# A change to a kernel

A Trainium2 kernel in raw Bass. Each change is traced through the code before it is run; then its result is given, and at the end why.

## The inputs

From the reference program:

~~~python
kernel_name = 'mk_adj_ffn_d2_adj_256_6cd0a5'
~~~

The reference program's inputs, by name, type and shape:

~~~text
x: float32 [4096, 256]
adj: float32 [4096, 4096]
L0_gnn_W: float32 [256, 256]
L0_gnn_B: float32 [256]
L0_ffn_W_in: float32 [256, 1160]
L0_ffn_conv_w: float32 [640, 4]
L0_ffn_conv_b: float32 [640]
L0_ffn_dt_bias: float32 [8]
L0_ffn_A_log: float32 [8]
L0_ffn_D: float32 [8]
L0_ffn_norm_w: float32 [512]
L0_ffn_W_out: float32 [512, 256]
L0_ffn_W_lin: float32 [256, 256]
L0_ffn_b_lin: float32 [256]
L1_gnn_gcn_w: float32 [256, 256]
L1_gnn_gcn_b: float32 [256]
L1_gnn_ln_g: float32 [256]
L1_gnn_ln_b: float32 [256]
L1_gnn_w_in: float32 [256, 1024]
L1_gnn_conv_w: float32 [512, 4]
L1_gnn_conv_b: float32 [512]
L1_gnn_w_xp: float32 [512, 48]
L1_gnn_w_dt: float32 [16, 512]
L1_gnn_b_dt: float32 [512]
L1_gnn_A_log: float32 [512, 16]
L1_gnn_D_skip: float32 [512]
L1_gnn_w_out: float32 [512, 256]
L1_ffn_Wr: float32 [256, 8]
L1_ffn_br: float32 [8]
L1_ffn_W1: float32 [8, 256, 512]
L1_ffn_b1: float32 [8, 512]
L1_ffn_W2: float32 [8, 512, 256]
L1_ffn_b2: float32 [8, 256]
L1_ffn_gamma: float32 [256]
L1_ffn_beta: float32 [256]
~~~

## The kernel

This version passes the check below. Parts that the changes do not touch are left out, as marked.

~~~python
import numpy as np
import concourse.bass as bass
from concourse import mybir
from contextlib import ExitStack
F32 = mybir.dt.float32
F32R = mybir.dt.float32r
U32 = mybir.dt.uint32
ALU = mybir.AluOpType
ACT = mybir.ActivationFunctionType
AX = mybir.AxisListType
N, D, TB = 4096, 256, 512
NB = N // TB
NJ = N // 128
NW = 5
AA, NSA, NPA, SHA, BA = 1500.0, 70, 56, 0.95, 0.3
SIDE, PRE, AHEAD, BAND = 0.95, 56, 500.0, 0.2
LAG = 5
EA, EB, ES = 3000.0, 0.0, 2000.0
EPS = 1e-5
TINY = 1e-18
LNEXP = "natural_log_exp_and_others"
TANH = "exp_and_others"
GELU = "gelu_and_others"
COLS = {}
_at = 0
for _name, _n in (("cw0", 24), ("cb0", 6), ("cw1", 16), ("cb1", 4), ("D0", 4), ("nw", 4), ("blin", 2), ("gcnb", 2),
                  ("lng", 2), ("lnb", 2), ("bdt", 4), ("A1", 64), ("D1", 4), ("gamma", 2), ("beta", 2)):
    COLS[_name] = (_at, _n)
    _at += _n
NCOL = _at
HALVED = COLS["D0"][0]
NROW = 256 + 32 + 8
class Line:
    def __init__(self, sem, times):
        self.sem, self.count, self.ops, self.times, self.clock, self.last = sem, 0, [], times, 0.0, 0.0
    def guess(self, after, cost, mark, late=0.0):
        start = max([self.clock] + [self.times.get((id(s), v), 0.0) for s, v in after])
        self.clock = start + cost
        self.times["now"] = max(self.times.get("now", 0.0), self.clock + late)
        if mark is not None:
            self.times[(id(mark[0]), mark[1])] = self.clock + late
    def __call__(self, fn, *after, signal=True, cost=200.0):
        after = list(flat(after))
        self.ops.append((after, fn, self.sem if signal else None, 1))
        self.count += signal
        mark = (self.sem, self.count) if signal else None
        self.guess(after, cost, mark)
        return mark
    def dma(self, lane, out, in_, *after, **kw):
        lane.count += 16
        after = list(flat(after))
        self.ops.append((after, lambda e: e.dma_start(out, in_, **kw), lane.sem, 16))
        self.guess(after, 60.0, (lane.sem, lane.count), 2500.0 + size(out) / 1.5)
        return (lane.sem, lane.count)
    def play(self, engine):
        seen = {}
        for after, fn, sem, step in self.ops:
            for s, value in after:
                if seen.get(id(s), 0) < value:
                    seen[id(s)] = value
                    engine.wait_ge(s, value)
            ins = fn(engine)
            if sem is not None:
                ins.then_inc(sem, step)
def tuple_of(tok):
    return None if tok is None else (id(tok[0]), tok[1])
def size(ap):
    n = 1
    for d in list(ap.shape)[1:]:
        n *= d
    return n
def weave(*parts):
    live = [[0.0, line, ease, g] for g, line, ease in parts]
    while live:
        part = min(live, key=lambda p: max(p[0], p[1].clock) - p[2])
        times = part[1].times
        times["now"] = 0.0
        got = next(part[3], "end")
        if isinstance(got, str):
            live.remove(part)
        else:
            part[0] = times["now"] if got is None else got
def pace(pe, other, ahead, *parts, fill=None, band=0.2, n_fill=65):
    live = [[g, 0, n, share] for g, n, share in parts]
    filled = 0
    while live:
        part = min(live, key=lambda p: p[1] * p[3] / p[2])
        if fill and (pe.clock < other() - ahead or filled / n_fill < part[1] * part[3] / part[2] - band):
            filled += 1
            if isinstance(next(fill, "end"), str):
                fill = None
            continue
        part[1] += 1
        if isinstance(next(part[0], "end"), str):
            if 1: print("STEPS", part[0].__name__, part[1:], filled, (pe.clock - other()))
            live.remove(part)
    if fill:
        run(fill)
def run(gen):
    for _ in gen:
        pass
def steps(gen, n):
    for _ in range(n):
        got = next(gen, "end")
        if isinstance(got, str):
            return
        yield got
class Lane:
    def __init__(self, sem):
        self.sem, self.count = sem, 0
def flat(after):
    for a in after:
        if a is None:
            continue
        if isinstance(a, list):
            yield from flat(a)
        else:
            yield a
class Slot:
    def __init__(self, buf):
        self.buf, self.free = buf, []
class Ring:
    def __init__(self, bufs):
        self.slots, self.at = [Slot(b) for b in bufs], 0
    def take(self):
        s = self.slots[self.at % len(self.slots)]
        self.at += 1
        assert s.free is not None, "the slot has no reader yet"
        over, s.free = s.free, None
        return s, over
def build(nc, t):
    with ExitStack() as ctx:
        def sem(name):
            return ctx.enter_context(nc.semaphore(name))
        def sb(c, name, shape, dt=F32):
            return c.enter_context(nc.sbuf_tensor(name, shape, dt))
        times = {}
        PE, DVE, SCA, POOL, SP = (Line(sem(n), times) for n in ("s_pe", "s_dve", "s_act", "s_pool", "s_sp"))
        lanes = {}
        def lane(name):
            if name not in lanes:
                lanes[name] = Lane(sem("d_" + name))
            return lanes[name]
        def mm(out, lhsT, rhs, start, stop, *after, signal=False, skip=False):
            return PE(lambda e: e.matmul(out, lhsT, rhs, start=start, stop=stop, skip_group_check=skip),
                      *after, signal=signal, cost=max(64, size(out)) * 1.667 + 4)
        def tr(out, in_, ident, *after, signal=False):
            return PE(lambda e: e.transpose(out, in_, ident), *after, signal=signal, cost=109)
        table = [None]
        def act(out, in_, func, *after, scale=1.0, bias=0.0, accum=None):
            need = {ACT.Ln: LNEXP, ACT.Exp: LNEXP, ACT.Tanh: TANH, ACT.Gelu: GELU}.get(func)
            if func == ACT.Exp and table[0] == TANH:
                need = TANH
            if need is not None and table[0] != need:
                table[0] = need
                SCA(lambda e: e.preload_act_table_set(need), signal=False, cost=1283)
            if accum is None:
                return SCA(lambda e: e.activation(out, in_, func, bias=bias, scale=scale), *after,
                           cost=size(out) / 1.2 + 120)
            return SCA(lambda e: e.activation(out, in_, func, bias=bias, scale=scale, accum_out=accum), *after,
                       cost=size(out) / 1.2 + 250)
        def split(x, hi, lo, *after, by=None):
            if by is None:
                a = DVE(lambda e: e.tensor_copy(hi, x), *after, cost=size(hi) * 0.6 + 130)
            else:
                a = act(hi, x, ACT.Identity, *after)
            return tt(DVE, lo, x, hi.bitcast(F32), ALU.subtract, a, *after)
        def mm3(out, w, x, start, stop, *after, signal=False):
            (wh, wl), (xh, xl) = w, x
            for i, (a, b) in enumerate(((wl, xh), (wh, xh), (wh, xl))):
                tok = PE(lambda e, a=a, b=b, i=i: e.matmul(out, a, b, start=start and i == 0, stop=stop and i == 2),
                         *after, signal=signal and i == 2, cost=size(out) / 2.4 + 3)
            return tok
        def tt(line, out, a, b, op, *after):
            return line(lambda e: e.tensor_tensor(out, a, b, op), *after,
                        cost=size(out) * (2.2 if line is POOL else 1.04) + 130)
        def ts(line, out, a, s1, s2, op0, op1, *after):
            if op1 is None:
                return line(lambda e: e.tensor_scalar(out, a, s1, None, op0), *after, cost=size(out) * 0.6 + 130)
            return line(lambda e: e.tensor_scalar(out, a, s1, s2, op0, op1), *after, cost=size(out) * 0.6 + 130)
        def stt(out, a, s, b, op0, op1, *after):
            return DVE(lambda e: e.scalar_tensor_tensor(out, a, s, b, op0, op1), *after, cost=size(out) * 1.04 + 130)
        def barrier():
            now = [(l.sem, l.count) for l in (PE, DVE, SCA, POOL) if l.count]
            now += [(l.sem, l.count) for l in lanes.values() if not l.sem in raw_sems]
            return now
        P = [ctx.enter_context(nc.psum_tensor(f"ps{i}", [128, 512], F32)) for i in range(8)]
        consts = sb(ctx, "consts", [128, 5, 128])
        ident, tri, trig, avg, one = (consts[:, i, :] for i in range(5))
        cols = sb(ctx, "cols", [128, NCOL])
        raw = [sb(ctx, f"raw{i}", [128, 2, TB]) for i in range(4)]
        msg = sb(ctx, "msg", [128, NJ, D])
        def col(name, i=0, n=1):
            a = COLS[name][0] + i
            return cols[:, a:a + n]
        c_tok = SP.dma(lane("consts"), consts[:, :, :], t["consts"])
        k_tok = SP.dma(lane("cols"), cols[:, :], t["cols"])
        k_tok = ts(DVE, cols[:, 0:HALVED], cols[:, 0:HALVED], 0.5, None, ALU.mult, None, k_tok)
        NCH = NB * NJ // 2
        raw_tok = {}
        raw_lanes = [lane(f"raw{i}") for i in range(4)]
        raw_sems = [l.sem for l in raw_lanes]
        def load_raw(g, *after):
            if g >= 2 * NCH:
                return
            ib, q = divmod(g % NCH, NJ // 2)
            raw_tok[g] = SP.dma(raw_lanes[g % 4], raw[g % 4][:, :, :], t["adjT"][ib, :, 2 * q:2 * q + 2, :], *after)
        def layer_norm(take, x, xc, sq, r, x_tok, free):
            m, over = take()
            for k in range(2):
                tok = mm(m.buf[:, :], avg, x[:, k, :], k == 0, k == 1, over, x_tok, c_tok, signal=k == 1)
            sub = tt(DVE, xc[:, :, :], x[:, :, :], m.buf[:, None, :].broadcast_to([128, 2, TB]), ALU.subtract, tok, free)
            m.free = [sub]
            yield
            s = act(sq[:, :, :], xc[:, :, :], ACT.Square, sub, free)
            yield
            v, over = take()
            for k in range(2):
                tok = mm(v.buf[:, :], avg, sq[:, k, :], k == 0, k == 1, over, s, signal=k == 1)
            yield
            l = act(r[:, :], v.buf[:, :], ACT.Ln, tok, free, bias=EPS)
            v.free = [l]
            l = act(r[:, :], r[:, :], ACT.Exp, l, scale=-0.5)
            yield
            done[0] = tt(DVE, xc[:, :, :], xc[:, :, :], r[:, None, :].broadcast_to([128, 2, TB]), ALU.mult, l)
        done = [None]
        def layer_norm_fine(take, x, xc, sq, r, x_tok, free):
            m, over = take()
            for k in range(2):
                tok = mm(m.buf[:, :], avg, x[:, k, :], k == 0, k == 1, over, x_tok, c_tok, signal=k == 1)
                yield
            sub = tt(DVE, xc[:, :, :], x[:, :, :], m.buf[:, None, :].broadcast_to([128, 2, TB]), ALU.subtract, tok, free)
            m.free = [sub]
            yield
            s = act(sq[:, :, :], xc[:, :, :], ACT.Square, sub, free)
            yield
            v, over = take()
            for k in range(2):
                tok = mm(v.buf[:, :], avg, sq[:, k, :], k == 0, k == 1, over, s, signal=k == 1)
                yield
            l = act(r[:, :], v.buf[:, :], ACT.Ln, tok, free, bias=EPS)
            v.free = [l]
            l = act(r[:, :], r[:, :], ACT.Exp, l, scale=-0.5)
            yield
            done[0] = tt(DVE, xc[:, :, :], xc[:, :, :], r[:, None, :].broadcast_to([128, 2, TB]), ALU.mult, l)
        cA = ExitStack()
        wgt = [sb(cA, f"wgt{i}", [128, 2, TB]) for i in range(NW)]
        W0 = sb(cA, "W0", [128, 2, D])
        Win = sb(cA, "Win", [128, 2, 1160])
        Wc = sb(cA, "Wc", [128, 4, D])
        rows = sb(cA, "rows", [128, NROW])
        Bbc, dtb, Abc = rows[:, 0:256], rows[:, 256:288], rows[:, 288:296]
        diagD = sb(cA, "diagD", [128, 4, 128])
        xbs = [sb(cA, f"xb{i}", [128, 2, TB]) for i in range(2)]
        xb = xbs[0]
        xc = sb(cA, "xc", [128, 2, TB])
        sq = sb(cA, "sq", [128, 2, TB])
        rr = sb(cA, "rr", [128, TB])
        xbc = sb(cA, "xbc", [128, 6, TB + 3])
        ccs = [sb(cA, f"cc{i}", [128, 6, TB]) for i in range(2)]
        cc = ccs[0]
        th = sb(cA, "th", [128, 2, TB])
        zs = [sb(cA, f"z{i}", [128, 4, TB]) for i in range(2)]
        sms = [sb(cA, f"sm{i}", [128, 4, 32]) for i in range(2)]
        ecd = sb(cA, "ecd", [128, 3, 4, 8])
        ms = sb(cA, "ms", [128, 4])
        rms = sb(cA, "rms", [128, 4])
        rdA = sb(cA, "rdA", [128, 8, 128])
        E = [sb(cA, f"E{i}", [128, 8, 128]) for i in range(2)]
# ... lines 270 to 272 left out
        cbms = [sb(cA, "cbm", [128, 128])] * 2
        tmp = sb(cA, "tmp", [128, 512])
        Y2 = sb(cA, "Y2", [128, 4, 512])
        YT = sb(cA, "YT", [128, 4, TB])
        h0 = sb(cA, "hs0", [64, 512])
        hd = sb(cA, "hd", [64, 512])
        w0_tok = POOL.dma(lane("W0"), W0[:, :, :], t["W0"])
        rows_tok = POOL.dma(lane("rows"), rows[:, :], t["rows"].broadcast_to([128, NROW]))
        win_tok = POOL.dma(lane("Win"), Win[:, :, :], t["Win"])
        wout_tok = POOL.dma(lane("Wout"), Y2[:, :, :], t["WoutT"])
        wlin_tok = POOL.dma(lane("Wlin"), YT[:, 0:2, 0:256], t["Wlin"])
        early = [SCA.dma(lane("xa"), xb[:, :, :], t["xT"][:, :, 0:TB]),
                 SCA.dma(lane("xb"), cc[:, 0:2, :], t["xT"][:, :, TB:2 * TB])]
        for g in range(4):
            load_raw(g)
        ring = Ring(P[2:8])
        take = ring.take
        a_tok = act(Abc, Abc, ACT.Exp, rows_tok)
        a_tok = ts(DVE, Abc, Abc, -1.0, None, ALU.mult, None, a_tok)
        win_tok = ts(DVE, Win[:, :, 0:512], Win[:, :, 0:512], 0.5, None, ALU.mult, None, win_tok)
        for m in range(4):
            dd_tok = ts(DVE, diagD[:, m, :], ident, col("D0", m), None, ALU.mult, None, c_tok, k_tok)
        woutT = Y2[:, 0:2, :]
        for m in range(4):
            b, over = take()
            for k in range(2):
                tok = mm(b.buf[:, 0:256], woutT[:, k, m * 128:(m + 1) * 128], YT[:, k, 0:256], k == 0, k == 1,
                         over, wout_tok, wlin_tok, signal=k == 1)
            wc_tok = ts(DVE, Wc[:, m, :], b.buf[:, 0:256], col("nw", m), None, ALU.mult, None, tok, k_tok)
            b.free = [wc_tok]
        zero_tok = [POOL(lambda e: e.memset(xbc[:, :, 0:3], 0.0)), POOL(lambda e: e.memset(h0[:, :], 0.0))]
        raw_read = {}
        w_tok = {}
# ... lines 306 to 324 left out
        def product_a(ib):
# ... lines 326 to 328 left out
            for q in range(NJ // 2):
# ... lines 330 to 332 left out
                for l in range(2):
                    j = 2 * q + l
                    for d in range(2):
                        tok = mm(P[d][:, :], msg[:, j, d * 128:(d + 1) * 128], wgt[g % NW][:, l, :], j == 0, j == NJ - 1,
                                 w_tok[g], msg1_tok[j], P_free[d] if j == 0 else None,
                                 signal=(l == 1 and d == 1) or j == NJ - 1)
                        if j == NJ - 1:
                            P_tok[d] = tok
# ... lines 341 to 349 left out
        x_free = []
        def messages_0(ib, xb, xc, sq, rr, ln):
            x_tok = early[ib] if ib < 2 else SP.dma(lane("x" + ln), xb[:, :, :], t["xT"][:, :, ib * TB:(ib + 1) * TB],
                                                    bufs.get(ln))
            yield from layer_norm(take, xb, xc, sq, rr, x_tok, bufs.get(ln))
            xn = done[0]
            yield
            last = []
            for s in range(4):
                b, over = take()
                for k in range(2):
                    tok = mm(b.buf[:, 0:256], xc[:, k, s * 128:(s + 1) * 128], W0[:, k, :], k == 0, k == 1,
                             over, xn, w0_tok, signal=k == 1)
                msg1_tok[4 * ib + s] = tt(DVE, msg[:, 4 * ib + s, :], b.buf[:, 0:256], Bbc, ALU.add, tok, rows_tok)
                b.free = [msg1_tok[4 * ib + s]]
                last = [tok]
# ... lines 366 to 370 left out
        for pair in range(NB // 2):
            weave((messages_0(2 * pair, xb, xc, sq, rr, "a"), PE, EA), (messages_0(2 * pair + 1, *second, "b"), PE, EA),
                  *([(steps(p, 16), PE, 0.0)] if pair else []))
        run(p)
        h_tok, h_read = zero_tok, []
        x2_tok, msg2_tok = {}, {}
        halo_tok = zero_tok
        free = {("xb", 0): bufs["a"], "xc": bufs["a"], ("cc", 0): bufs["b"], "th": bufs["b"]}
        x1_tok, pre_tok = {}, {}
        def evac_a(ib):
            p = ib % 2
            a = POOL.dma(lane(f"xl{p}"), xbs[p][:, :, :], t["xT"][:, :, ib * TB:(ib + 1) * TB], free.get(("xb", p)))
            for k in range(2):
                a = tt(DVE, xbs[p][:, k, :], xbs[p][:, k, :], P[k][:, :], ALU.add, a, P_tok[k])
                P_free[k] = [a]
            x1_tok[ib] = a
        ring_p, ring_s = Ring(P[2:4]), Ring(P[4:8])
        for s, o in zip(ring_p.slots + ring_s.slots, ring.slots):
            s.free = o.free
        def pre_a(ib):
            nonlocal halo_tok
            take = ring_p.take
            p = ib % 2
            xb, cc, z, sm = xbs[p], ccs[p], zs[p], sms[p]
            yield from layer_norm_fine(take, xb, xc, sq, rr, x1_tok[ib], free["xc"])
            xn = done[0]
            yield
            b, over = take()
            for s in range(4):
                for k in range(2):
                    tok = mm(b.buf[:, 8 * s:8 * s + 8], xc[:, k, s * 128:(s + 1) * 128], Win[:, k, 1152:1160],
                             k == 0, k == 1, over, xn, win_tok, signal=k == 1)
            yield
            v, av, dt, dA = sm[:, 0, :], sm[:, 1, :], sm[:, 2, :], sm[:, 3, :]
            a = tt(DVE, v, b.buf[:, 0:32], dtb, ALU.add, tok, rows_tok, free.get(("sm", p)))
            b.free = [a]
            yield
            a = act(av, v, ACT.Abs, a)
            a = act(av, av, ACT.Exp, a, scale=-1.0)
            a = act(av, av, ACT.Ln, a, bias=1.0)
            yield
            dt_tok = stt(dt, v, 0.0, av, ALU.max, ALU.add, a)
            dA_tok = tt(DVE, dA.rearrange("p (c h) -> p c h", c=4), dt.rearrange("p (c h) -> p c h", c=4),
                        Abc[:, None, :].broadcast_to([128, 4, 8]), ALU.mult, dt_tok, a_tok)
            cv, sil = [], []
            tf = free["th"]
            def silu(what, w, *after):
                tz = (th, sq)[len(sil) % 2]
                a = act(tz[0:w, :, :], what, ACT.Tanh, *after, tf, sil[-2:-1])
                yield
                sil.append(stt(what, tz[0:w, :, :], 1.0, what, ALU.add, ALU.mult, a))
            for m in range(6):
                w = 128 if m < 4 else 64
                c0 = 512 + 128 * m if m < 4 else 1024 + 64 * (m - 4)
                b, over = take()
                for k in range(2):
                    tok = mm(b.buf[0:w, :], Win[:, k, c0:c0 + w], xc[:, k, :], k == 0, k == 1, over, signal=k == 1)
                    yield
                a = act(xbc[0:w, m, 3:TB + 3], b.buf[0:w, :], ACT.Identity, tok, halo_tok)
# ... lines 430 to 432 left out
                a = ts(DVE, c, xbc[0:w, m, 0:TB], col("cw0", 4 * m)[0:w, :], col("cb0", m)[0:w, :],
                       ALU.mult, ALU.add, a, k_tok, free.get(("cc", p)))
                for k in range(1, 4):
                    a = stt(c, xbc[0:w, m, k:k + TB], col("cw0", 4 * m + k)[0:w, :], c, ALU.mult, ALU.add, a)
                    if k == 1:
                        yield
                        if m < 4:
                            b, over = take()
                            for i in range(2):
                                tok = mm(b.buf[:, :], xc[:, i, m * 128:(m + 1) * 128], Win[:, i, 0:512], i == 0, i == 1,
                                         over, signal=i == 1)
                                yield
# ... lines 445 to 449 left out
                if m % 2:
                    yield from silu(cc[0:w, m - 1:m + 1, :], w, cv)
                    last_x = sil[-1]
                    if m < 4:
                        yield from silu(z[:, m - 1:m + 1, :], 128, zt)
                        last_z = sil[-1]
            halo_tok = [POOL(lambda e: e.tensor_copy(xbc[:, 0:4, 0:3], xbc[:, 0:4, TB:TB + 3]), cv),
# ... lines 457 to 461 left out
        def ssd_a(ib):
# ... lines 463 to 514 left out
            def outer(s):
# ... lines 516 to 532 left out
                for m in range(4):
                    mm(Y.buf[:, m * 128:(m + 1) * 128], cc[:, m, ts_], diagD[:, m, :], m == 0, False, over, dd_tok,
                       skip=True)
                h_tok = tt(DVE, h0[:, :], hd[:, :], S.buf[0:64, :], ALU.add, st, hd_tok, off)
                S.free = [h_tok]
                yield
                for h in range(8):
                    dia = mm(Y.buf[:, h * 64:(h + 1) * 64], Es[:, h, :], xd[:, h * 64:(h + 1) * 64], False, h == 7,
                             M_tok, xd_tok, signal=h == 7, skip=True)
                free[("s", s % 2)] = [dia, st, xdec_tok]
                yield
                a = tt(DVE, tmp[:, :], tmp[:, :], Y.buf[:, :], ALU.add, a, dia)
                Y.free = [a]
                a = tt(DVE, Y2[:, s, :], tmp[:, :], z[:, s, :], ALU.mult, a, z_tok, free.get("Y2"), wc_tok)
                yield
                a = act(tmp[:, :], Y2[:, s, :], ACT.Square, a, accum=ms[:, s:s + 1])
                tmp_free = [a]
                ms_tok.append(a)
                made["off"], made["dia"], made["st"] = off, dia, st
            yield from inner(0)
            yield
            for s in range(4):
                if s < 3:
                    yield from inner(s + 1)
                    yield
                yield from outer(s)
            off, dia, st, a = made["off"], made["dia"], made["st"], ms_tok[-1]
            xdec_tok = made[3][2]
            free[("cc", p)], free[("z", p)], free["rdA"] = [dia, off], [a], rd_free
            free["ecd"] = [st, h_tok, a, xdec_tok]
            free[("sm", p)] = [rd_free, h_tok]
            a = act(rms[:, :], ms[:, :], ACT.Ln, ms_tok, scale=1.0 / 512, bias=EPS)
            rms_tok = act(rms[:, :], rms[:, :], ACT.Exp, a, scale=-0.5)
            yield
            y3 = {}
            y3[0] = ts(DVE, Y2[:, 0, :], Y2[:, 0, :], rms[:, 0:1], None, ALU.mult, None, rms_tok)
            for s in range(4):
                b, over = take()
                for m in range(4):
                    tok = tr(b.buf[:, m * 128:(m + 1) * 128], Y2[:, s, m * 128:(m + 1) * 128], ident, over, y3[s],
                             signal=m == 3)
                if s < 3:
                    y3[s + 1] = ts(DVE, Y2[:, s + 1, :], Y2[:, s + 1, :], rms[:, s + 1:s + 2], None, ALU.mult, None, rms_tok)
                yield
                yt = act(YT[:, :, s * 128:(s + 1) * 128], b.buf[:, :].rearrange("p (m l) -> p m l", m=4), ACT.Identity,
                         tok, free.get("YT"))
                b.free = [yt]
            free["Y2"] = tok
            yield
            for m in range(2):
                b, over = take()
                for k in range(4):
                    tok = mm(b.buf[:, :], Wc[:, k, m * 128:(m + 1) * 128], YT[:, k, :], k == 0, k == 3, over, yt, wc_tok,
                             signal=k == 3)
                    yield
                x2 = stt(xb[:, m, :], b.buf[:, :], col("blin", m), xb[:, m, :], ALU.add, ALU.add, tok)
                b.free = [x2]
            free["YT"] = tok
            x2_tok[ib] = POOL.dma(lane(f"x2_{ib}"), t["x2"][:, :, ib * TB:(ib + 1) * TB], xb[:, :, :], x2)
            yield
            yield from layer_norm_fine(take, xb, Y2[:, 0:2, :], Y2[:, 2:4, :], tmp, x2, [free["Y2"], tmp_free])
            xn = done[0]
            free[("xb", p)] = [xn, x2_tok[ib]]
            free["tmp"] = [xn]
            yield
            a = None
            for s in range(4):
                b, over = take()
                for k in range(2):
                    tok = mm(b.buf[:, 0:256], Y2[:, k, s * 128:(s + 1) * 128], Wg[:, k, :], k == 0, k == 1,
                             over, xn, wg_tok, signal=k == 1)
                yield
                if ib < NB - 2:
                    a = act(YT[:, s // 2, s % 2 * 256:s % 2 * 256 + 256], b.buf[:, 0:256], ACT.Identity, tok, free["YT"])
                else:
                    a = msg2_tok[4 * ib + s] = act(msg[:, 4 * ib + s, :], b.buf[:, 0:256], ACT.Identity, tok, last_a[0])
                b.free = [a]
            free["Y2"] = [tok]
            if ib < NB - 2:
                m2_tok[ib] = POOL.dma(lane(f"m2_{ib}"), t["m2"][:, 4 * ib:4 * ib + 4, :].rearrange("p a d -> p (a d)"),
                                    YT[:, 0:2, :].rearrange("p a d -> p (a d)"), a)
                free["YT"] = [m2_tok[ib]]
# ... lines 615 to 618 left out
        def product_b(ib):
            for q in range(NJ // 2):
                g = NCH + ib * (NJ // 2) + q
                for l in range(2):
                    j = 2 * q + l
                    for d in range(2):
                        tok = mm(P[d][:, :], msg[:, j, d * 128:(d + 1) * 128], raw[g % 4][:, l, :], j == 0, j == NJ - 1,
                                 raw_tok[g], msg2_tok[j], P_free[d] if j == 0 else None,
                                 signal=(l == 1 and d == 1) or j == NJ - 1)
                        if j == NJ - 1:
                            P_tok[d] = tok
# ... lines 630 to 635 left out
        p1 = product_a(1)
        others = lambda: max(DVE.clock, SCA.clock, POOL.clock)
        pace(PE, others, AA, (pre_a(0), NPA, 1.0), fill=p1, n_fill=65)
        for ib in range(NB):
            parts, fill = [(ssd_a(ib), NSA, 1.0)], None
            if ib + 1 < NB:
                evac_a(ib + 1)
                parts.append((pre_a(ib + 1), NPA, SHA))
            if ib + 2 < NB:
                fill = product_a(ib + 2)
            elif ib + 2 == NB:
                last_a[0] = list(P_tok)
                for b in range(NB - 2):
                    tok = SP.dma(lane(f"m2l{b}"), msg[:, 4 * b:4 * b + 4, :], t["m2"][:, 4 * b:4 * b + 4, :],
                                 m2_tok[b], P_tok)
                    for s in range(4):
                        msg2_tok[4 * b + s] = tok
                pb = product_b(0)
                fill = steps(pb, 24)
            else:
                fill = steps(pb, 32)
            pace(PE, others, AA, *parts, fill=fill, band=BA, n_fill=65)
        run(pb)
        over_a = barrier()
        cA.close()
        cB = ExitStack()
        w1 = sb(cB, "w1", [128, 2, 1024])
        wxp = sb(cB, "wxp", [128, 4, 48])
        wdt = sb(cB, "wdt", [16, 512])
        wo1 = sb(cB, "wo1", [128, 4, D])
        sums = sb(cB, "sums", [128, 2, NB])
        u = [sb(cB, f"u{i}", [128, 4, TB]) for i in range(2)]
        sz = [sb(cB, f"sz{i}", [128, 4, TB]) for i in range(2)]
        dtt = [sb(cB, f"dt{i}", [128, 4, TB]) for i in range(2)]
        du = sb(cB, "du", [128, 4, TB])
        bcr = [sb(cB, f"bc{i}", [128, 2, TB]) for i in range(3)]
        dBr = Ring([sb(cB, f"dB{i}", [128, TB]) for i in range(4)])
        hr = Ring([sb(cB, f"h{i}", [128, 4, TB]) for i in range(3)])
        acc = sb(cB, "acc", [128, 4, TB])
        Ct = [sb(cB, f"Ct{i}", [128, 4, 48]) for i in range(2)]
        hst = sb(cB, "hst", [128, 16, 4])
        xcb = sb(cB, "xcb", [128, 4, TB + 3])
        hb = sb(cB, "hb", [128, 2, TB])
        sq1 = sb(cB, "sq1", [128, 2, TB])
        x3 = sb(cB, "x3", [128, 2, TB])
        r1 = sb(cB, "r1", [128, TB])
        th1 = sb(cB, "th1", [128, 2, TB])
        dbc = sb(cB, "dbc", [48, TB])
        ring_b, dAr, hTr = Ring(P[2:4]), Ring(P[4:6]), Ring(P[6:8])
        for s, o in zip(ring_b.slots + dAr.slots + hTr.slots, ring_p.slots + ring_s.slots):
            s.free = o.free
        takeb = ring_b.take
        w_tok1 = SP.dma(lane("w1"), w1[:, :, :], t["w1"], over_a)
        wxp_tok = SP.dma(lane("wxp"), wxp[:, :, :], t["wxp"], over_a)
        wdt_tok = SP.dma(lane("wdt"), wdt[:, :], t["wdt"], over_a)
        wo1_tok = SP.dma(lane("wo1"), wo1[:, :, :], t["wo1"], over_a)
        w_tok1 = ts(DVE, w1[:, :, 512:1024], w1[:, :, 512:1024], 0.5, None, ALU.mult, None, w_tok1, over_a)
        A1 = cols[:, COLS["A1"][0]:COLS["A1"][0] + 64]
        a = act(A1, A1, ACT.Exp, k_tok)
        A1_tok = ts(DVE, A1, A1, -1.0, None, ALU.mult, None, a)
        halo1 = [POOL(lambda e: e.memset(xcb[:, :, 0:3], 0.0), over_a)]
        hst_tok = [POOL(lambda e: e.memset(hst[:, :, :], 0.0), over_a)]
        SCA(lambda e: e.activation(th1[:, 0, 0:1], cols[:, 0:1], ACT.Identity), over_a)
        fb = {}
        u_tok, sz_tok, dt1_tok, bcs_tok = {}, {}, {}, {}
        h_prev = {n: hst_tok for n in range(16)}
        hb_tok = {}
        def evac_b(ib):
            for k in range(2):
                hb_tok[ib] = act(hb[:, k, :], P[k][:, :], ACT.Relu, P_tok[k], fb.get("hb"), k_tok,
                                 bias=col("gcnb", k))
                P_free[k] = [hb_tok[ib]]
        def pre_b(ib):
            nonlocal halo1
            p = ib % 2
            yield from layer_norm_fine(takeb, hb, hb, sq1, r1, hb_tok[ib], None)
            a = done[0]
            for k in range(2):
                xn = ts(DVE, hb[:, k, :], hb[:, k, :], col("lng", k), col("lnb", k), ALU.mult, ALU.add, a)
            yield
            cv = []
            tf = fb.get("th")
            halo = []
            for m in range(4):
                b, over = takeb()
                for k in range(2):
                    tok = mm(b.buf[:, :], w1[:, k, m * 128:(m + 1) * 128], hb[:, k, :], k == 0, k == 1, over, xn, w_tok1,
                             signal=k == 1)
                    yield
                a = act(xcb[:, m, 3:TB + 3], b.buf[:, :], ACT.Identity, tok, halo1)
                b.free = [a]
                yield
                c = u[p][:, m, :]
                a = ts(DVE, c, xcb[:, m, 0:TB], col("cw1", 4 * m), col("cb1", m), ALU.mult, ALU.add, a, fb.get(("u", p)))
                b, over = takeb()
                for k in range(1, 4):
                    a = stt(c, xcb[:, m, k:k + TB], col("cw1", 4 * m + k), c, ALU.mult, ALU.add, a)
                    if k < 3:
                        tok = mm(b.buf[:, :], w1[:, k - 1, 512 + m * 128:640 + m * 128], hb[:, k - 1, :], k == 1, k == 2,
                                 over, signal=k == 2)
                        yield
                cv.append(a)
                zt = act(sz[p][:, m, :], b.buf[:, :], ACT.Identity, tok, fb.get(("sz", p)))
                b.free = [zt]
                yield
                if m % 2:
                    what = u[p][:, m - 1:m + 1, :]
                    a = act(th1[:, :, :], what, ACT.Tanh, cv, tf)
                    yield
                    a = stt(what, th1[:, :, :], 1.0, what, ALU.add, ALU.mult, a)
                    tf = [a]
                    u_tok[ib] = a
                    what = sz[p][:, m - 1:m + 1, :]
                    a = act(th1[:, :, :], what, ACT.Tanh, zt, tf)
                    yield
                    sz_tok[ib] = stt(what, th1[:, :, :], 1.0, what, ALU.add, ALU.mult, a)
                    tf = [sz_tok[ib]]
            fb["hb"] = [tok]
            halo1 = [SCA(lambda e: e.activation(xcb[:, :, 0:3], xcb[:, :, TB:TB + 3], ACT.Identity), cv)]
            yield
            b, over = takeb()
            for k in range(4):
                tok = mm(b.buf[0:48, :], wxp[:, k, :], u[p][:, k, :], k == 0, k == 3, over, u_tok[ib], wxp_tok,
                         signal=k == 3)
                if k % 2:
                    yield
            db = act(dbc[:, :], b.buf[0:48, :], ACT.Identity, tok, fb.get("dbc"))
            b.free = [db]
            bcs_tok[ib] = SP.dma(lane("bcs"), t["bc"][ib], dbc[16:32, :], db)
            yield
            for m in range(4):
                b, over = takeb()
                tok = mm(b.buf[:, :], wdt[:, m * 128:(m + 1) * 128], dbc[0:16, :], True, True, over, db, wdt_tok,
                         signal=True)
                yield
                v = act(dtt[p][:, m, :], b.buf[:, :], ACT.Identity, tok, fb.get(("dt", p)), bias=col("bdt", m))
                b.free = [v]
                yield
# ... lines 774 to 794 left out
        def load_bc(upto):
            for i in range(len(bc_tok), upto + 1):
                ib, n = divmod(i, 8)
                if ib not in bcs_tok:
                    return
                src = t["bc"][ib][2 * n:2 * n + 2, :].rearrange("(o n) s -> o n s", o=1)
                bc_tok[i] = SP.dma(lane(f"bc{i % 3}"), bcr[i % 3][:, :, :], src.broadcast_to([128, 2, TB]), bcs_tok[ib],
                                   bc_free.get(i - 3))
        def scan():
# ... lines 804 to 827 left out
            def transposes(j):
                if 0 <= j < 64 * NB:
                    n, s = divmod(j, 4)
                    b, over = hTr.take()
                    for m in range(4):
                        tok = tr(b.buf[:, m * 128:(m + 1) * 128], hs[n].buf[:, m, s * 128:(s + 1) * 128], ident, over,
                                 h_toks[4 * n + m], signal=m == 3)
                    trs[j] = (b, tok)
                    if s == 3:
                        hs[n].free = [tok, h_prev[n % 16]]
# ... lines 838 to 852 left out
            def gates(ib):
                p = ib % 2
                for m in range(4):
                    b, over = hTr.take()
                    for s in range(4):
                        tok = tr(b.buf[:, s * 128:(s + 1) * 128], acc[:, s, m * 128:(m + 1) * 128], ident, over,
                                 acc_tok[s], signal=s == 3)
                    a = stt(u[p][:, m, :], u[p][:, m, :], col("D1", m), b.buf[:, :], ALU.mult, ALU.add, tok,
                            fb["dt", p])
                    b.free = [a]
                    g_tok = tt(DVE, u[p][:, m, :], u[p][:, m, :], sz[p][:, m, :], ALU.mult, a, sz_tok[ib])
                fb["acc"] = [tok]
                fb["sz", p] = [g_tok]
                gate_tok[ib] = g_tok
            exps(0)
            yield
            for k in range(64 * NB + LAG):
                if k < 64 * NB:
# ... lines 871 to 875 left out
                    s_tok = DVE(lambda e, h=hs[n], a=a, b=b, m=m, n=n % 16: e.tensor_tensor_scan(
                        h.buf[:, m, :], a.buf[:, :], b.buf[:, :], hst[:, n, m:m + 1], ALU.mult, ALU.add),
                        a_tok, b_tok, h_prev[n % 16], over_h, cost=660)
                    b.free, a.free = [s_tok], [s_tok]
                    h_toks[k] = s_tok
                if k % 4 == 1 and 5 <= k < 64 * NB + 4:
                    n = k // 4 - 1
                    h_prev[n % 16] = [act(hst[:, n % 16, :], hs[n].buf[:, :, TB - 1], ACT.Identity,
# ... lines 884 to 894 left out
        x3_free = [over_a]
        xs_tok, xn3_tok = {}, {}
        sum_toks = []
        def post_b(ib):
            nonlocal x3_free
            p = ib % 2
            blk = slice(ib * TB, (ib + 1) * TB)
            while ib not in gate_tok:
                yield
            x_tok = SP.dma(lane("x3"), x3[:, :, :], t["x2"][:, :, blk], x2_tok[ib], x3_free)
            for m in range(2):
                b, over = takeb()
                for k in range(4):
                    tok = mm(b.buf[:, :], wo1[:, k, m * 128:(m + 1) * 128], u[p][:, k, :], k == 0, k == 3, over,
                             gate_tok[ib], wo1_tok, signal=k == 3)
                    yield
                x_tok = tt(DVE, x3[:, m, :], x3[:, m, :], b.buf[:, :], ALU.add, tok, x_tok)
                b.free = [x_tok]
                yield
            fb[("u", p)] = [tok]
            xs_tok[ib] = SP.dma(lane(f"x3s{ib}"), t["x3"][:, :, blk], x3[:, :, :], x_tok)
            yield from layer_norm_fine(takeb, x3, x3, sq1, r1, [x_tok], [xs_tok[ib]])
            xn = done[0]
            sum_toks.append(DVE(lambda e: e.tensor_reduce(sums[:, :, ib], x3[:, :, :], AX.X, ALU.add), xn))
            xn3_tok[ib] = SP.dma(lane(f"xn3{ib}"), t["xn3"][:, :, blk], x3[:, :, :], xn)
            x3_free = [xn3_tok[ib], sum_toks[-1]]
            yield
        def chain(*gens):
            for g in gens:
                yield from g
        evac_b(0)
        pace(PE, lambda: DVE.clock, AHEAD, (pre_b(0), PRE, 1.0), fill=product_b(1))
        scanning = scan()
        for ib in range(NB):
            sides, n = [], 0
            if ib + 1 < NB:
                evac_b(ib + 1)
            if ib >= 1:
                sides.append(post_b(ib - 1))
                n += 24
            if ib + 1 < NB:
                sides.append(pre_b(ib + 1))
                n += PRE
            parts = [(steps(scanning, 64), 64, 1.0), (chain(*sides), n, SIDE)]
            pace(PE, lambda: DVE.clock, AHEAD, *parts, fill=product_b(ib + 2) if ib + 2 < NB else None)
        run(scanning)
        xn = raw[0:3]
        xn_tok, xr_tok, c_free = {}, {}, {}
        def load_c(ib):
            if ib < NB:
                xn_tok[ib] = SP.dma(lane(f"cxn{ib % 3}"), xn[ib % 3][:, :, :], t["xn3"][:, :, ib * TB:(ib + 1) * TB],
                                    P_tok, xn3_tok[ib], c_free.get(("xn", ib - 3)))
        for ib in range(3):
            load_c(ib)
# ... lines 949 to 976 left out
        def load_r(ib):
            if ib < NB:
                blk = slice(ib * TB, (ib + 1) * TB)
                xr_tok[ib] = SP.dma(lane(f"cxr{ib % 3}"), xr[ib % 3][:, :, :], t["x3"][:, :, blk], over_b,
                                    xs_tok[ib], c_free.get(("xr", ib - 3)))
        load_r(0)
        x_tok, gt, o_tok = {}, {}, {}
        def parts_of_x(ib):
            if ib < NB:
                xp = xs[ib % 2]
                x_tok[ib] = split(xn[ib % 3][:, :, :], xp[0][:, :, :], xp[1][:, :, :], xn_tok[ib],
                                  c_free.get(("xs", ib - 2)))
        parts_of_x(0)
        a = DVE(lambda e: e.tensor_reduce(mean[:, :], sums[:, :, :], AX.X, ALU.add), over_b, sum_toks)
        b, over = takec()
# ... lines 992 to 994 left out
        def softmax_row(x, y, a):
            mx, s, rs = row[13][:, 0:1], row[14][:, 0:1], row[15][:, 0:1]
            a = DVE(lambda e: e.tensor_reduce(mx, x, AX.X, ALU.max), a)
            a = ts(DVE, y, x, mx, None, ALU.subtract, None, a)
            a = act(y, y, ACT.Exp, a, accum=s)
            a = DVE(lambda e: e.reciprocal(rs, s), a)
            return ts(DVE, y, y, rs, None, ALU.mult, None, a)
        a = stt(row[0], b.buf[0:1, 0:8], 1.0 / N, br[:, :], ALU.mult, ALU.add, tok, br_tok)
        b.free = [a]
# ... lines 1004 to 1016 left out
        b, over = takec()
        tok = mm(b.buf[:, 0:2], one[0:1, :], row[11][:, 0:2], True, True, over, a, signal=True)
        tw_tok = DVE(lambda e: e.tensor_copy(tw[:, :], b.buf[:, 0:2]), tok)
        b.free = [tw_tok]
        e_tok, got = {}, {}
        def load_expert(k, name, dst, pat):
            def go(e):
                if k not in got:
                    got[k] = e.value_load(idx[0:1, k:k + 1], min_val=0, max_val=7)
                return e.dma_start(dst, t[name][bass.ds(got[k], 1)].rearrange(pat))
            ln = lane(f"{name}{k}")
            ln.count += 16
            SP.ops.append((list(flat([idx_tok, over_b])), go, ln.sem, 16))
            e_tok[name, k] = (ln.sem, ln.count)
# ... lines 1031 to 1040 left out
        def second_matrices():
            nonlocal b2_tok
            for k in range(2):
                a = ts(DVE, W2[:, k, :, :], W2[:, k, :, :], tw[:, k:k + 1], None, ALU.mult, None, tw_tok, e_tok["W2", k])
                ew.append(split(W2[:, k, :, :], W2s[0][:, k, :, :], W2s[1][:, k, :, :], a, by=SCA))
                yield
            a = ts(DVE, b2[:, 0, :], b2[:, 0, :], tw[:, 0:1], None, ALU.mult, None, e_tok["b2", 0])
            b2_tok = stt(b2c[:, :], b2[:, 1, :], tw[:, 1:2], b2[:, 0, :], ALU.mult, ALU.add, a, e_tok["b2", 1])
# ... lines 1049 to 1080 left out
        def ending(ib):
            oo = o[ib % 2]
            yield from layer_norm(takec, oo, oo, sq2[ib % 2], r2[ib % 2], o_tok[ib], c_free.get(("o", ib - 2)))
            a = done[0]
            yield
            for k in range(2):
                a = ts(DVE, oo[:, k, :], oo[:, k, :], col("gamma", k), col("beta", k), ALU.mult, ALU.add, a)
            a = tt(DVE, oo[:, :, :], oo[:, :, :], xr[ib % 3][:, :, :], ALU.add, a, xr_tok[ib])
            c_free[("xr", ib)] = a
            c_free[("o", ib)] = SP.dma(lane(f"out{ib % 2}"), t["out"][:, :, ib * TB:(ib + 1) * TB], oo[:, :, :], a)
            load_r(ib + 3)
# ... lines 1092 to 1105 left out
        def _(e):
            SP.play(e)
            for s, v in ends:
                e.wait_ge(s, v)
            for ln in lanes.values():
                e.wait_ge(ln.sem, ln.count)
        @block.tensor
        def _(e):
            PE.play(e)
        @block.vector
        def _(e):
            DVE.play(e)
        @block.scalar
        def _(e):
            SCA.play(e)
        @block.gpsimd
        def _(e):
            POOL.play(e)
def kernel(**inputs):
# ... lines 1125 to 1128 left out
    def tiles(w):
        return w.reshape(-1, 128, w.shape[-1]).transpose(1, 0, 2)
    def cols(v):
        return v.reshape(-1, 128).T
    def pad(v):
        return np.concatenate([v, np.zeros((64,) + v.shape[1:], f)])
# ... lines 1135 to 1140 left out
    parts = {
        "cw0": cw.reshape(6, 128, 4).transpose(1, 0, 2).reshape(128, 24), "cb0": cols(cb),
        "cw1": a["L1_gnn_conv_w"].reshape(4, 128, 4).transpose(1, 0, 2).reshape(128, 16),
        "cb1": cols(a["L1_gnn_conv_b"]), "D0": cols(np.repeat(a["L0_ffn_D"], 64)), "nw": cols(a["L0_ffn_norm_w"]),
        "blin": cols(a["L0_ffn_b_lin"]), "gcnb": cols(a["L1_gnn_gcn_b"]), "lng": cols(a["L1_gnn_ln_g"]),
        "lnb": cols(a["L1_gnn_ln_b"]), "bdt": cols(a["L1_gnn_b_dt"]),
# ... lines 1147 to 1151 left out
    arrays = {
# ... lines 1153 to 1156 left out
        "rows": np.concatenate([a["L0_gnn_B"], np.tile(a["L0_ffn_dt_bias"], 4), a["L0_ffn_A_log"]])[None],
# ... lines 1158 to 1168 left out
    t = {k[3:]: nc.dram_tensor(k, v.shape, mybir.dt.from_np(v.dtype), kind="ExternalInput").ap()
         for k, v in arrays.items()}
    for name, shape in (("x2", (128, 2, N)), ("x3", (128, 2, N)), ("xn3", (128, 2, N)), ("m2", (128, NJ, D)), ("bc", (NB, 16, TB))):
        t[name] = nc.dram_tensor("tmp_" + name, shape, F32, kind="Internal").ap()
    t["out"] = nc.dram_tensor("out_0", (128, 2, N), F32, kind="ExternalOutput").ap()
# ... lines 1174 to 1178 left out
~~~

## The check

Each version is built for the chip and then run in the instruction-level simulator with its race detector on. The run must end, and the outputs must be finite and agree with the reference within bounds. A version can fail by a data race, a semaphore race, a deadlock, NaN or inf, wrong values, a read of memory that it has not written, or a refusal by the build. The simulator fills memory that was never written with NaN and refuses most reads of bytes that still belong to an earlier tile.

## Change 1, to the kernel above

~~~diff
--- before.py
+++ after.py
@@ -12,7 +12,7 @@
 NB = N // TB
 NJ = N // 128
 NW = 5
-AA, NSA, NPA, SHA, BA = 1500.0, 70, 56, 0.95, 0.3
+AA, NSA, NPA, SHA, BA, UP = 1500.0, 70, 56, 0.95, 0.3, 0.1
 SIDE, PRE, AHEAD, BAND = 0.95, 56, 500.0, 0.2
 LAG = 5
 EA, EB, ES = 3000.0, 0.0, 2000.0
@@ -80,12 +80,13 @@
             live.remove(part)
         else:
             part[0] = times["now"] if got is None else got
-def pace(pe, other, ahead, *parts, fill=None, band=0.2, n_fill=65):
+def pace(pe, other, ahead, *parts, fill=None, band=0.2, up=1.0, n_fill=65):
     live = [[g, 0, n, share] for g, n, share in parts]
     filled = 0
     while live:
         part = min(live, key=lambda p: p[1] * p[3] / p[2])
-        if fill and (pe.clock < other() - ahead or filled / n_fill < part[1] * part[3] / part[2] - band):
+        behind = part[1] * part[3] / part[2] - filled / n_fill
+        if fill and (pe.clock < other() - ahead and behind > -up or behind > band):
             filled += 1
             if isinstance(next(fill, "end"), str):
                 fill = None
@@ -206,43 +207,26 @@
             ib, q = divmod(g % NCH, NJ // 2)
             raw_tok[g] = SP.dma(raw_lanes[g % 4], raw[g % 4][:, :, :], t["adjT"][ib, :, 2 * q:2 * q + 2, :], *after)
         def layer_norm(take, x, xc, sq, r, x_tok, free):
+            a = tt(POOL, r[:, :], x[:, 0, :], x[:, 1, :], ALU.add, x_tok, free)
+            yield
             m, over = take()
-            for k in range(2):
-                tok = mm(m.buf[:, :], avg, x[:, k, :], k == 0, k == 1, over, x_tok, c_tok, signal=k == 1)
+            tok = mm(m.buf[:, :], avg, r[:, :], True, True, over, a, c_tok, signal=True)
+            yield
             sub = tt(DVE, xc[:, :, :], x[:, :, :], m.buf[:, None, :].broadcast_to([128, 2, TB]), ALU.subtract, tok, free)
             m.free = [sub]
             yield
-            s = act(sq[:, :, :], xc[:, :, :], ACT.Square, sub, free)
+            a = act(sq[:, :, :], xc[:, :, :], ACT.Square, sub, free)
+            a = tt(POOL, sq[:, 0, :], sq[:, 0, :], sq[:, 1, :], ALU.add, a)
             yield
             v, over = take()
-            for k in range(2):
-                tok = mm(v.buf[:, :], avg, sq[:, k, :], k == 0, k == 1, over, s, signal=k == 1)
-            yield
-            l = act(r[:, :], v.buf[:, :], ACT.Ln, tok, free, bias=EPS)
-            v.free = [l]
-            l = act(r[:, :], r[:, :], ACT.Exp, l, scale=-0.5)
-            yield
-            done[0] = tt(DVE, xc[:, :, :], xc[:, :, :], r[:, None, :].broadcast_to([128, 2, TB]), ALU.mult, l)
+            tok = mm(v.buf[:, :], avg, sq[:, 0, :], True, True, over, a, signal=True)
+            yield
+            a = act(r[:, :], v.buf[:, :], ACT.Ln, tok, bias=EPS)
+            v.free = [a]
+            a = act(r[:, :], r[:, :], ACT.Exp, a, scale=-0.5)
+            yield
+            done[0] = tt(DVE, xc[:, :, :], xc[:, :, :], r[:, None, :].broadcast_to([128, 2, TB]), ALU.mult, a)
         done = [None]
-        def layer_norm_fine(take, x, xc, sq, r, x_tok, free):
-            m, over = take()
-            for k in range(2):
-                tok = mm(m.buf[:, :], avg, x[:, k, :], k == 0, k == 1, over, x_tok, c_tok, signal=k == 1)
-                yield
-            sub = tt(DVE, xc[:, :, :], x[:, :, :], m.buf[:, None, :].broadcast_to([128, 2, TB]), ALU.subtract, tok, free)
-            m.free = [sub]
-            yield
-            s = act(sq[:, :, :], xc[:, :, :], ACT.Square, sub, free)
-            yield
-            v, over = take()
-            for k in range(2):
-                tok = mm(v.buf[:, :], avg, sq[:, k, :], k == 0, k == 1, over, s, signal=k == 1)
-                yield
-            l = act(r[:, :], v.buf[:, :], ACT.Ln, tok, free, bias=EPS)
-            v.free = [l]
-            l = act(r[:, :], r[:, :], ACT.Exp, l, scale=-0.5)
-            yield
-            done[0] = tt(DVE, xc[:, :, :], xc[:, :, :], r[:, None, :].broadcast_to([128, 2, TB]), ALU.mult, l)
         cA = ExitStack()
         wgt = [sb(cA, f"wgt{i}", [128, 2, TB]) for i in range(NW)]
         W0 = sb(cA, "W0", [128, 2, D])
@@ -392,7 +376,7 @@
             take = ring_p.take
             p = ib % 2
             xb, cc, z, sm = xbs[p], ccs[p], zs[p], sms[p]
-            yield from layer_norm_fine(take, xb, xc, sq, rr, x1_tok[ib], free["xc"])
+            yield from layer_norm(take, xb, xc, sq, rr, x1_tok[ib], free["xc"])
             xn = done[0]
             yield
             b, over = take()
@@ -590,7 +574,7 @@
             free["YT"] = tok
             x2_tok[ib] = POOL.dma(lane(f"x2_{ib}"), t["x2"][:, :, ib * TB:(ib + 1) * TB], xb[:, :, :], x2)
             yield
-            yield from layer_norm_fine(take, xb, Y2[:, 0:2, :], Y2[:, 2:4, :], tmp, x2, [free["Y2"], tmp_free])
+            yield from layer_norm(take, xb, Y2[:, 0:2, :], Y2[:, 2:4, :], tmp, x2, [free["Y2"], tmp_free])
             xn = done[0]
             free[("xb", p)] = [xn, x2_tok[ib]]
             free["tmp"] = [xn]
@@ -654,7 +638,7 @@
                 fill = steps(pb, 24)
             else:
                 fill = steps(pb, 32)
-            pace(PE, others, AA, *parts, fill=fill, band=BA, n_fill=65)
+            pace(PE, others, AA, *parts, fill=fill, band=BA, up=UP, n_fill=65)
         run(pb)
         over_a = barrier()
         cA.close()
@@ -708,7 +692,7 @@
         def pre_b(ib):
             nonlocal halo1
             p = ib % 2
-            yield from layer_norm_fine(takeb, hb, hb, sq1, r1, hb_tok[ib], None)
+            yield from layer_norm(takeb, hb, hb, sq1, r1, hb_tok[ib], None)
             a = done[0]
             for k in range(2):
                 xn = ts(DVE, hb[:, k, :], hb[:, k, :], col("lng", k), col("lnb", k), ALU.mult, ALU.add, a)
@@ -913,7 +897,7 @@
                 yield
             fb[("u", p)] = [tok]
             xs_tok[ib] = SP.dma(lane(f"x3s{ib}"), t["x3"][:, :, blk], x3[:, :, :], x_tok)
-            yield from layer_norm_fine(takeb, x3, x3, sq1, r1, [x_tok], [xs_tok[ib]])
+            yield from layer_norm(takeb, x3, x3, sq1, r1, [x_tok], [xs_tok[ib]])
             xn = done[0]
             sum_toks.append(DVE(lambda e: e.tensor_reduce(sums[:, :, ib], x3[:, :, :], AX.X, ALU.add), xn))
             xn3_tok[ib] = SP.dma(lane(f"xn3{ib}"), t["xn3"][:, :, blk], x3[:, :, :], xn)
~~~

### Trace

1. The diff, hunk by hunk.
 - Constants: `UP = 0.1` is added.
 - `pace`: a new parameter `up=1.0` and a new test `behind`, which decides when `fill` is stepped. Only emission order changes.
 - `layer_norm`: rewritten. A POOL add writes `r` from `x[:,0]` and `x[:,1]`; one matmul of `avg` by `r` goes into a ring bank; a POOL add folds `sq[:,1]` into `sq[:,0]`; one matmul reads `sq[:,0]`; Ln and Exp then overwrite `r`, and Ln loses `free`.
 - `layer_norm_fine`: removed. Its four callers (`pre_a`, `ssd_a`, `pre_b`, `post_b`) now call `layer_norm`, with `rr`, `tmp`, `r1` and `r1` as `r`.
 - The `pace` call in phase A's block loop passes `up=UP`.

2. `pace`. Can the new test break correctness? Each `Line` call records waits only on tokens already made, so any emission order is topological and no cycle of engine waits can form from it. With `up=1.0`, `behind > -up` is the looser case, and the loop still ends because a main part advances whenever `fill` is not taken; an exhausted `fill` becomes None. `filled / n_fill` with 65 is a plain number. No deadlock comes from here.

3. Arithmetic. The old form was avg·x0 + avg·x1 in PSUM; the new one is avg·(x0+x1). These are the same sum up to rounding. The same holds for the squares. Each matmul has start and stop both True, one 512-column fp32 output in one bank. Values agree.

4. Operand legality. The POOL adds touch `x`, `r` and `sq`, which in the callers are `xb`, `hb`, `x3`, `Y2`, `tmp`, `rr`, `r1`, `sq1`: all SBUF. The Trainium skill says GpSimd cannot access PSUM, and no PSUM operand is given to it. Shapes: `r` is [128, 512] and `x[:, k, :]` is [128, 512]. Legal.

5. Ring slots. `take()` now has a yield before `m.free` is set. Does another take meet `free is None`? In phase B only the sides chain uses the two-slot `ring_b`, one generator at a time. In `pre_a` and `ssd_a` the rings are separate (`ring_p`, `ring_s`). In `messages_0` the six-slot ring has two generators, each holding one slot here. The assertion is not met on the printed lines.

6. Order inside one norm. POOL writes `r`; the matmul waits on `a`; `sub` waits on that matmul's `tok`, so even the in-place case `x is xc` (`hb`, `x3`, `oo`) is written after POOL's read of it. Square waits on `sub`, the POOL fold on Square, the second matmul on the fold, Ln on that matmul. Ln's overwrite of `r` therefore follows the first matmul's read. Within one call the chain is complete, and dropping `free` from Ln is covered by the first add.

7. Now the start of `r`'s life. Formerly `r` was first written by Ln, after `sub` (DVE) → Square → matmul. Because `sub` sits later on DVE than the previous norm's final multiply, and the vector queue is strict FIFO with the semaphore count passing the multiply's, that Ln followed the previous reader of `r`. Now the first write is on POOL and waits only on `x_tok, free`. Does each caller's pair cover the previous reader of `r`?

8. `ssd_a`: `r` is `tmp`; `free` holds `tmp_free`, the last Square that wrote `tmp`, and `x2` is a late DVE token. Earlier DVE work on `tmp` precedes it. Covered. `post_b`: `x_tok` is the DVE add into `x3[:, 1, :]`, emitted after the preceding `pre_b`'s multiply on DVE, so its count implies that multiply is done. Covered. `ending`: `c_free[("o", ib-2)]` is the output DMA, after that norm's multiply on the same `r2`. Covered. `pre_a`: `free["xc"]` is set on left-out lines, and `messages_0` rests on `bufs`, also partly left out; neither is judged.

9. `pre_b`: `layer_norm(takeb, hb, hb, sq1, r1, hb_tok[ib], None)`. `free` is None, so POOL waits on `hb_tok[ib]` only. By hand:
 - `pre_b(0)`: first use of `r1`, in memory released by phase A. `hb_tok[0]` is an ACT token, emitted after phase B's dummy activation that waits on `over_a`; memsets on POOL also wait on `over_a`. Covered.
 - ib=0 of the loop: `evac_b(1)` is emitted after `pre_b(0)`. `hb_tok[1]` waits on `fb["hb"] = [tok]`, the last matmul reading `hb`, which follows `xn` and hence the multiply that read `r1`. Covered.
 - ib=1: `evac_b(2)` is emitted first and fixes `hb_tok[2]`. Then `sides` is `post_b(0)`, `pre_b(2)` in a chain. `post_b(0)` runs its norm on `r1`: POOL fold of `sq1`, Ln and Exp on ACT writing `r1`, the DVE multiply reading `r1`. Then `pre_b(2)` emits a POOL add writing `r1`, waiting on `hb_tok[2]`.

10. What orders that add after `post_b(0)`'s Exp and multiply? `hb_tok[2]` is Relu, emitted before them, waiting on `P_tok`, `fb["hb"]` from `pre_b(1)`, and `k_tok`; none depends on `post_b(0)`. The POOL queue puts the add behind `post_b(0)`'s fold of `sq1`, but that fold comes before the matmul, Ln, Exp and multiply. So once the fold is done, POOL may start the write while ACT is still to write `r1` and DVE still to read it. That is both write-write and write-read with no wait.

11. Could another POOL instruction between carry a wait on a late enough DVE count? `scan` and `exps` are partly left out and may put POOL work in. After the multiply `post_b` yields once, and the next step of the chain is the add, so little of `scan` comes between. A product buffer's wait there would be on a `dBr` slot's `s_tok` from four steps earlier, which tends to precede the multiply. The pattern recurs for ib=2 to 6, so every occasion would need such luck.

12. `sq1` across the same border: Square waits on `sub`, later on DVE than the multiply. That one is safe; `r1` alone is exposed.

13. Weighing. Phase A looks ordered on the printed lines, and nothing points to a build refusal or deadlock. The fault is the unguarded POOL write of `r1` in `pre_b(2)` against `post_b(0)`'s Exp and multiply. Wrong values could follow, but the race detector should meet the unordered accesses first. A data race is forecast; unseen POOL waits in `scan` are the residual doubt.

Verdict before the run: it fails with a data race (chance of passing: 12 in 100).

### Result

The version failed with a data race.

~~~text
RaceCondition: Single-core race (core 0)
WRITE(r1) without proper synchronization with prior op WRITE(r1) which is Pool instruction #326, but this WRITE is only synchronized with Pool instructions through #322.
Prior Instruction I-18460 :  PL TensorTensor out=[dt.float32@r1_set:[[512, 128], [1, 512]]] in=[dt.float32@hb_set:[[1024, 128], [1, 512]], dt.float32@hb_set+512:[[1024, 128], [1, 512]]] op=AluOpType.add  update:S[s_pool]++1
Current Instruction I-16040 : ACT Activation wait:S[s_pe]>=813 out=[dt.float32@r1_set:[[512, 128], [1, 512]]] in=[dt.float32@ps3_set:[[512, 128], [1, 512]], 0.00001, 1, 0] func=ActivationFunctionType.Ln  update:S[s_act]++1
~~~

## Trying a fix

Step 10 found it. Pool #326 is `pre_b`'s add of the `hb` halves into `r1`; the current write is `post_b`'s Ln from `ps3`, ordered through its matmul (`s_pe` 813) only behind Pool #322. The add must wait for `post_b`'s final multiply, the last reader of `r1`.

~~~diff
--- before.py
+++ after.py
@@ -693,5 +693,5 @@
             nonlocal halo1
             p = ib % 2
-            yield from layer_norm(takeb, hb, hb, sq1, r1, hb_tok[ib], None)
+            yield from layer_norm(takeb, hb, hb, sq1, r1, hb_tok[ib], fb.get("r1"))
             a = done[0]
             for k in range(2):
@@ -900,4 +900,5 @@
             yield from layer_norm(takeb, x3, x3, sq1, r1, [x_tok], [xs_tok[ib]])
             xn = done[0]
+            fb["r1"] = [xn]
             sum_toks.append(DVE(lambda e: e.tensor_reduce(sums[:, :, ib], x3[:, :, :], AX.X, ALU.add), xn))
             xn3_tok[ib] = SP.dma(lane(f"xn3{ib}"), t["xn3"][:, :, blk], x3[:, :, :], xn)
~~~

`chain` emits all of `post_b` before the next `pre_b`, so `fb["r1"]` names an existing DVE token that follows Ln, Exp and the multiply. The Pool add then waits for them all. Every wait still points to earlier emitted work, so no cycle arises, and no memory is added. The remaining risk is another early Pool write of a norm buffer whose guard lies on left-out lines, such as those of `messages_0`, `pre_a` or `ending`. Chance of passing: 88 in 100.

The patched version passed the check.

The pass confirms that making POOL wait for `post_b`'s multiply closes the reported race; it was not run on a chip. This is a cure. It gives up the overlap of `pre_b`'s first add, and of POOL work queued behind it, with the end of `post_b`'s norm. The forecast's "names an existing DVE token" is false for `pre_b(0)` and `pre_b(1)`: no `post_b` has run, so `fb.get("r1")` is None there.

## Why change 1 failed

The code decides it: `play` issues only the waits listed in `after`; beyond them an instruction has only its engine's own queue order. The Trainium skill's architecture overview gives the same rule: engines run independently unless a semaphore orders them, so a chip could scale by a wrong `r1` (not run).

Before the change the first write of `r` was Ln. Its chain through `sub` on DVE put it behind the earlier multiply, which had itself waited on the earlier Exp. So the `None` that `pre_b` passes as `free` was harmless.

The trace in hindsight. The forecast was right. Steps 9 and 10 decided it: "waiting on `hb_tok[2]`", with nothing depending on `post_b(0)`. The message reports the Ln against the POOL add; step 10 opens with Exp and the multiply, but it also places Ln after the fold and says that ACT "is still to write `r1`".

Step 5 is false in "only the sides chain uses the two-slot `ring_b`": `pre_b(0)` uses it too, run directly by `pace`. One generator at a time still holds. Step 4's list of operands leaves out `sq`, and also `ending`'s `oo`, `sq2` and `r2` and the operands that `messages_0` gets through `second`, which are set on left-out lines.

Step 11 rested on the left-out `scan`; its "four steps earlier" fits the four slots of `dBr`, but the lines that take them are left out. The result settles that doubt, since no POOL wait there closed the gap. Step 8's "Covered" for `ending` leaves out the first two blocks, whose `c_free` entry is absent and whose `o_tok` is set on left-out lines. For `post_b` the patched version adds no wait on `r1` and passes, in line with that step's argument.

To carry over. When the first write of a scratch buffer shared by several calls moves to another engine or earlier in the routine, check at each call that the new writer is ordered after the previous call's last write and last read, by a wait, direct or through other instructions, or an explicit drain; an empty wait list may have been safe only through the old writer's chain of waits.
